# A change to a kernel

A Trainium2 kernel in raw Bass. Each change is traced through the code before it is run; then its result is given, and at the end why.

## The inputs

From the reference program:

~~~python
kernel_name = 'mk_seq_postln_d1_jaxref_r4_20a0b9'
_drawn_inputs = setup_inputs
def setup_inputs(seed: int=0):
    np.random.seed(seed)
    _w = jnp.asarray
    def _L0_attn_setup():
        import jax, jax.numpy as jnp
        import numpy as np
        HIDDEN = 512
        KEY = 512
        EPS = 1e-05
        key = jax.random.key(seed)
        k1, k2, k3 = jax.random.split(key, 3)
        B, S = (4, 512)
        x = jax.random.normal(k1, (B, S, HIDDEN), dtype=jnp.float32)
        bq = 1.0 / np.sqrt(HIDDEN)
        qkv = jax.random.uniform(k2, (HIDDEN, KEY * 3), minval=-bq, maxval=bq, dtype=jnp.float32)
        bo = 1.0 / np.sqrt(KEY)
        o_proj = jax.random.uniform(k3, (KEY, HIDDEN), minval=-bo, maxval=bo, dtype=jnp.float32)
        gamma = jnp.ones((HIDDEN,), dtype=jnp.float32)
        beta = jnp.zeros((HIDDEN,), dtype=jnp.float32)
        return {'x': x, 'qkv': qkv, 'o_proj': o_proj, 'gamma': gamma, 'beta': beta}
    _L0_attn_in = _L0_attn_setup()
    def _L0_ffn_setup():
        import jax, jax.numpy as jnp
        import numpy as np
        TOP_K = 2
        key = jax.random.key(seed)
        ks = jax.random.split(key, 5)
        B, S, D, INTER, E = (4, 512, 512, 512, 8)
        x = jax.random.normal(ks[0], (B, S, D), dtype=jnp.float32)
        w1 = jax.random.normal(ks[1], (INTER, D), dtype=jnp.float32) * (1.0 / np.sqrt(D))
        w3 = jax.random.normal(ks[2], (INTER, INTER), dtype=jnp.float32) * (1.0 / np.sqrt(INTER))
        w2 = jax.random.normal(ks[3], (D, INTER), dtype=jnp.float32) * (1.0 / np.sqrt(INTER))
        wr = jax.random.normal(ks[4], (E, D), dtype=jnp.float32) * (1.0 / np.sqrt(D))
        return {'x': x, 'w1': w1, 'w3': w3, 'w2': w2, 'wr': wr}
    _L0_ffn_in = _L0_ffn_setup()
    _d = {'L0_attn_x': _L0_attn_in['x'], 'L0_attn_qkv': _L0_attn_in['qkv'], 'L0_attn_o_proj': _L0_attn_in['o_proj'], 'L0_attn_gamma': _L0_attn_in['gamma'], 'L0_attn_beta': _L0_attn_in['beta'], 'L0_ffn_w1': _L0_ffn_in['w1'], 'L0_ffn_w3': _L0_ffn_in['w3'], 'L0_ffn_w2': _L0_ffn_in['w2'], 'L0_ffn_wr': _L0_ffn_in['wr']}
    _x0 = _d['L0_attn_x']
    _d['L0_attn_x'] = jax.random.normal(jax.random.fold_in(jax.random.key(seed), 1), (4, 2048, 512), dtype=_x0.dtype)
    del _x0
    return _d
def setup_inputs(seed=0):
    import zlib
    import numpy as np
    out = dict(_drawn_inputs(seed))
    spreads = {'L0_attn_gamma': (1.0, 0.6), 'L0_attn_beta': (0.0, 0.504)}
    factors = {'L0_attn_qkv': 3.067, 'L0_attn_o_proj': 2.912, 'L0_ffn_w1': 8.0, 'L0_ffn_wr': 8.0}
    for name, (base, spread) in spreads.items():
        noise = np.random.default_rng([zlib.crc32(name.encode()), seed]).standard_normal(out[name].shape)
        drawn = base * np.exp(spread * noise) if base else spread * noise
        out[name] = jnp.asarray(drawn.astype(out[name].dtype))
    for name, factor in factors.items():
        out[name] = (out[name] * factor).astype(out[name].dtype)
    return out
~~~

## The kernel

This version passes the check below. Parts that the changes do not touch are left out, as marked.

~~~python
from contextlib import ExitStack
import concourse.bass as bass
from concourse import mybir
from concourse.alu_op_type import AluOpType as ALU
F32 = mybir.dt.float32
F32R = mybir.dt.float32r
BF16 = mybir.dt.bfloat16
U32 = mybir.dt.uint32
ACT = mybir.ActivationFunctionType
AX = mybir.AxisListType
P = 128
D = 512
DC = D // P
EPS = 1e-5
MASKED = -3.0e38
E = 8
TOP_K = 2
DMA = 16
def attention_mlp(nc, x, wq_t, wk_t, wv_t, wo, gamma, beta, w1_t, w3_t, w2_t, wr_t, out):
    B, S = 4, x.shape[0] // 4
    TILES = S // P
    GROUP = 4
    GROUPS = TILES // GROUP
    SCALE = float(D) ** -0.5
    def chunks(t):
        return t // GROUP + 1
    def key_start(t, c):
        return GROUP * P * c - (P if c == chunks(t) - 1 and t % GROUP == 0 and t else 0)
    def width(t, c):
        return (key_start(t, c + 1) if c + 1 < chunks(t) else (t + 1) * P) - key_start(t, c)
    SLOTS = 4
    USES = TILES // SLOTS
    ROW_SCALARS = 6 * 8
    BEFORE = [sum(chunks(u) for u in range(t)) for t in range(TILES + 1)]
    CHUNKS = BEFORE[TILES]
    FAR = 2 * GROUP
    P_BLOCK = P * GROUP * P
    p_scratch = nc.dram_tensor("p_scratch", [2 * GROUP * P_BLOCK], F32, kind="Internal").ap()
    x1_scratch = nc.dram_tensor("x1_scratch", [B * S, D], F32, kind="Internal").ap()
    with ExitStack() as whole:
        def sb(name, shape, dt=F32, ctx=whole):
            return ctx.enter_context(nc.sbuf_tensor(name, shape, dt))
        def sem(name):
            return whole.enter_context(nc.semaphore(name))
        psum = whole.enter_context(nc.psum_tensor("psum", [P, 8, 512], F32))
# ... lines 46 to 87 left out
        probs = sb("probs", [P, S], F32, stage01)
        pt_hi = sb("pt_hi", [P, 2, GROUP * P], F32R, stage01)
        turned = ExitStack()
        pt_f = sb("pt_f", [P, 2, GROUP * P], F32, turned)
# ... lines 92 to 95 left out
        ATTN = 6
        XBANK = 7
# ... lines 98 to 101 left out
        PARTS = (slice(0, 1), slice(1, DC))
# ... lines 103 to 118 left out
        v_hi_ready = sem("v_hi_ready")
        v_ready = sem("v_ready")
        scores_ready = sem("scores_ready")
        bias_ready = sem("bias_ready")
        probs_ready = sem("probs_ready")
        probs_turned = sem("probs_turned")
        p_stored = [sem(f"p_stored{c}") for c in range(GROUP)]
        p_loaded = [sem(f"p_loaded{c}") for c in range(GROUP)]
        pt_hi_ready = sem("pt_hi_ready")
        pt_ready = sem("pt_ready")
        pv_done = sem("pv_done")
        res_loaded = [sem(f"res_loaded{i}") for i in range(SLOTS)]
        res_doubled = sem("res_doubled")
# ... lines 132 to 139 left out
        variance_ready = sem("variance_ready")
        rstd_ready = sem("rstd_ready")
        shift_ready = sem("shift_ready")
        own = sem("own")
        PAIRS = TILES // 2
        FIRST_PAIRS = 3
        PEELED = 2
        WARMING = 14
        XUNITS = 4
        def turn_bank(n):
            return TURN0 + n % 2
        TURNS = []
        for t in range(TILES):
            if t < GROUP:
                TURNS.append(("v", t))
            if t % GROUP == GROUP - 1 and t + 1 < TILES:
                TURNS += [("v", t + 1 + j) for j in range(GROUP)]
            if t < FAR:
                TURNS += [("p", t, c) for c in range(chunks(t))]
        def turn_use(t, c):
            return TURNS.index(("p", t, c))
        def v_use(tile):
            return TURNS.index(("v", tile))
        NG = B * S // (GROUP * P)
        stage2 = ExitStack()
# ... lines 165 to 209 left out
        LOGIT = 4
        LOGIT_T = 5
        ACC = 7
        FINAL = 6
# ... lines 214 to 253 left out
        def fold_bank(n):
            return n if n < 7 else 3
        def h2_bank(n):
            return (n + 2) % 4
        def split_product(pe, bank, ws, w_lo, ms, m_lo_, first, last, n=512):
            o = psum[:, bank, 0:n]
            pe.matmul(o, ws, ms, start=first, stop=False, skip_group_check=True)
            pe.matmul(o, w_lo, ms, start=False, stop=False, skip_group_check=True)
            return pe.matmul(o, ws, m_lo_, start=False, stop=last, skip_group_check=True)
        QUADRANTS, LANES = 4, 32
        LOADS = QUADRANTS * DMA
        def load_x1(engine, slot, first_row):
            rows_of = x1_scratch[bass.ds(first_row, GROUP * P), :].rearrange("(t j) (c q i) -> q j c t i", j=LANES, q=QUADRANTS, i=LANES)
            for q in range(QUADRANTS):
                engine.dma_start(x1_in[q * LANES:(q + 1) * LANES, slot].rearrange("j c (t i) -> j c t i", i=LANES),
                                 rows_of[q]).then_inc(x1_loaded[slot], DMA)
        def through_dram(b, t, c):
            tiles_with = [u for u in range(FAR, TILES) if chunks(u) > c]
            return b * len(tiles_with) + tiles_with.index(t) + 1
        def p_rows(t, c):
            at = (t % 2 * GROUP + c) * P_BLOCK
            return p_scratch[at:at + P * width(t, c)]
        block = whole.enter_context(nc.Block())
        start_at_one = [*out_stored, out_ready, shift_ready, xt_ready, affine_ready, probs_turned, pv_done, probs_ready, pt_ready,
                        attn_read, h2_ready, h1_hi_ready, h2_hi_ready, logits_copied]
        @block.sync
        def _(sp):
# ... lines 281 to 290 left out
            def store_p(b, t, c):
                w, at = width(t, c), key_start(t, c)
                sp.wait_ge(probs_ready, 1 + b * CHUNKS + BEFORE[t] + c + 1)
                sp.dma_start(p_rows(t, c).rearrange("(r n) -> r n", n=w), probs[:, at:at + w]).then_inc(p_stored[c], DMA)
            def load_p(b, t, c):
                w, at = width(t, c), key_start(t, c)
                sp.wait_ge(p_stored[c], through_dram(b, t, c) * DMA)
                rows_of = p_rows(t, c).rearrange("(r j k q i) -> q j k r i", j=LANES, k=w // P, q=QUADRANTS, i=LANES)
                for q in range(QUADRANTS):
                    sp.dma_start(probs[q * LANES:(q + 1) * LANES, at:at + w].rearrange("j (k r i) -> j k r i", k=w // P, i=LANES),
                                 rows_of[q]).then_inc(p_loaded[c], DMA)
            def store_x1(b, t):
                sp.wait_ge(x1_ready, b * TILES + t + 1)
                sp.dma_start(x1_scratch[bass.ds(b * S + t * P, P), :], tok[:, t % SLOTS, :]).then_inc(x1_stored[t % SLOTS], DMA)
            def store_out(b, t):
                sp.wait_ge(out_ready, 1 + b * TILES + t + 1)
                sp.dma_start(out[bass.ds(b * S + t * P, P), :], tok[:, t % SLOTS, :]).then_inc(out_stored[t % SLOTS], DMA)
            def tile(b, t, before=True):
                slot = t % SLOTS
                sp.wait_ge(out_stored[slot], 1 + (b * USES + t // SLOTS) * DMA)
                sp.dma_start(tok[:, slot, :], x[bass.ds(b * S + t * P, P), :]).then_inc(res_loaded[slot], DMA)
                if t >= FAR:
                    for c in range(chunks(t)):
                        store_p(b, t, c)
                    for c in range(2):
                        load_p(b, t, c)
                if t >= 2:
                    store_x1(b, t - 2)
                elif before:
                    store_x1(b - 1, TILES + t - 2)
                if t >= 3:
                    store_out(b, t - 3)
                elif before:
                    store_out(b - 1, TILES + t - 3)
                if t >= FAR:
                    for c in range(2, chunks(t)):
                        load_p(b, t, c)
            for t in range(3):
                tile(0, t, before=False)
            with sp.Fori(0, B - 1) as b:
                for t in range(3, TILES):
# ... lines 332 to 334 left out
            for t in range(3, TILES):
                tile(B - 1, t)
            sp.wait_ge(scores_ready, B * CHUNKS)
            for i in range(SLOTS):
                sp.wait_ge(x1_stored[i], 2 * GROUP // SLOTS * DMA)
# ... lines 340 to 345 left out
            for i in range(SLOTS):
                sp.wait_ge(x1_stored[i], B * USES * DMA)
            sp.wait_ge(pv_done, 1 + B * CHUNKS)
            sp.dma_start(w2_sb[:], w2_t.rearrange("(c p) n -> p c n", p=P)).then_inc(w2_loaded, DMA)
            sp.dma_start(rows[:], x1_scratch[0:E, :]).then_inc(rows_loaded, DMA)
# ... lines 351 to 361 left out
        def _(pool):
# ... lines 363 to 383 left out
            def norm_x(b, pair):
                n = b * PAIRS + pair
                pool.wait_ge(x_variance, n + 1)
                scale_and_shift(2, 4, x_rstd, n * 3, x_shift)
            def norm_behind(b, t, a=0, z=2):
                n = b * TILES + t
                pool.wait_ge(variance_ready, n + 1)
                if z == 2:
                    pool.wait_ge(out_ready, 1 + n - 1)
                scale_and_shift(a, z, rstd_ready, n * 3, shift_ready)
            def tile(b, t, last=False, before=True):
                g, k = t // GROUP, t % GROUP
                pool.wait_ge(res_loaded[t % SLOTS], (b * USES + t // SLOTS + 1) * DMA)
                y = tok[:, t % SLOTS, :]
                pool.tensor_tensor(y, y, y, ALU.add).then_inc(res_doubled, 1)
                if k == 3 and g + 2 < GROUPS:
                    norm_x(b, 2 * (g + 2))
                if k == 3 and g + 2 == GROUPS and not last:
                    norm_x(b + 1, 0)
                if t:
                    norm_behind(b, t - 1, z=2 if before or t > 1 else 1)
                elif before:
                    norm_behind(b - 1, TILES - 1)
                if t == TILES - 1 and not last:
                    norm_x(b + 1, 2)
                if k == 0 and g + 1 < GROUPS:
                    norm_x(b, 2 * (g + 1) + 1)
                if t == TILES - 2 and not last:
                    norm_x(b + 1, 1)
            def batch(b, last):
                for t in range(PEELED, TILES):
                    tile(b, t, last)
                if not last:
                    for t in range(PEELED):
                        tile(b + 1, t)
# ... lines 419 to 424 left out
            batch(B - 1, True)
            pool.wait_ge(scores_ready, B * CHUNKS)
            for buffer in (wr_s, gates_s, h2_hi, h2_lo):
                pool.memset(buffer[:].bitcast(F32), 0.0).then_inc(zeros_ready, 1)
            pool.wait_ge(pv_done, 1 + B * CHUNKS)
            pool.memset(fold_rows[:], 0.0).then_inc(fold_memset, 1)
            pool.wait_ge(fold_memset, 1)
# ... lines 432 to 441 left out
            def exp(i):
                pool.wait_ge(logits_shifted, i + 1)
                pool.tensor_tensor(expo[:], euler[:], shifted[:], ALU.pow).then_inc(exp_ready, 1)
# ... lines 445 to 451 left out
        def _(act):
            def weights_to_hi(pair, chunks_=range(DC)):
                for c in chunks_:
                    for i in (2 * pair, 2 * pair + 1):
                        act.wait_ge(weights_loaded[i][min(c, 1)], DMA)
                        act.activation(raw_hi[i][:, c, :], raw[i][:, c, :], ACT.Copy).then_inc(weights_hi, 1)
            def fold_to_hi(pair):
                for n in range(pair * DC, (pair + 1) * DC):
                    act.wait_ge(fold_done, n + 1)
                    act.activation((m_hi, wvo_hi)[pair][:, n % DC, :], psum[:, fold_bank(n), :], ACT.Copy).then_inc(fold_hi, 1)
            def load_x(b, pair):
                for slot in range(2):
                    act.dma_start(xin[:, slot, :], x[bass.ds(b * S + (2 * pair + slot) * P, P), :]).then_inc(x_loaded[slot], DMA)
            def turn_x(b, g, u, more=True):
                n = g * XUNITS + u
                act.wait_ge(xt_ready, 1 + b * (GROUPS * XUNITS) + n)
                act.wait_ge(x_turned, b * (GROUPS * XUNITS) + n + 1)
                for k in range(2):
                    c = 2 * (u % 2) + k
                    last = act.activation(affine[:, 256 * k:256 * (k + 1)], psum[:, XBANK, 256 * k:256 * (k + 1)],
                                          ACT.Identity, bias=beta_sb[:, c:c + 1], scale=gamma_sb[:, c:c + 1])
                last.then_inc(affine_ready, 1)
                if u % 2 == 1 and more:
                    if n // 2 + 1 < TILES // 2:
                        load_x(b, n // 2 + 1)
                    else:
                        load_x(b + 1, 0)
            def project_g(b, g):
                for j in range(DC):
                    act.wait_ge(g_projected, b * (GROUPS * DC) + g * DC + j + 1)
                    act.activation(g_hi[:, j, :], psum[:, j, :], ACT.Copy).then_inc(g_hi_ready, 1)
            def normalise(slot, o, y):
                return act.activation(o, y, ACT.Identity, bias=shift[:, slot:slot + 1], scale=rstd[:, slot:slot + 1])
            def norm_x(b, pair):
                act.wait_ge(x_shift, b * PAIRS + pair + 1)
                normalise(2, xin[:, 0, :], xin[:, 0, :])
                normalise(3, xin[:, 1, :], xin[:, 1, :]).then_inc(x_normed, 1)
# ... lines 489 to 495 left out
                    act.wait_ge(x1_stored[slot], (b * USES + (t - 1) // SLOTS + 1) * DMA)
                    y = tok[:, slot, :]
                    normalise(1, y, y).then_inc(out_ready, 1)
            def project_v(b, tile):
                act.wait_ge(v_projected, b * TILES + tile + 1)
                act.activation(v_hi[:, tile, :], psum[:, turn_bank(v_use(tile)), :], ACT.Copy).then_inc(v_hi_ready, 1)
            def exp(b, t, c):
                if c == 0:
                    act.wait_ge(bias_ready, b * TILES + t + 1)
                w, at = width(t, c), key_start(t, c)
                if t:
                    overlap = [u for u in range(chunks(t - 1)) if key_start(t - 1, u) < at + w]
                    act.wait_ge(probs_turned, 1 + b * CHUNKS + BEFORE[t - 1] + overlap[-1] + 1)
                act.activation(probs[:, at:at + w], psum[:, c, 0:w], ACT.Exp, bias=bias[:, t % 2:t % 2 + 1],
                               scale=SCALE, accum_out=sums4[:, t % 2, c:c + 1]).then_inc(probs_ready, 1)
            def exp_first(b):
                act.wait_ge(bias_ready, (b + 1) * TILES + 1)
                act.wait_ge(probs_turned, 1 + b * CHUNKS + BEFORE[TILES - 1] + 1)
                w = width(0, 0)
                act.activation(probs[:, 0:w], psum[:, 0, 0:w], ACT.Exp, bias=bias[:, 0:1],
                               scale=SCALE, accum_out=sums4[:, 0, 0:1]).then_inc(probs_ready, 1)
            def turn_probs(b, t, c):
                n = BEFORE[t] + c
                act.wait_ge(probs_turned, 1 + b * CHUNKS + n + 1)
                act.wait_ge(pv_done, 1 + b * CHUNKS + max(n - 1, 0))
                w = width(t, c)
                turned_ = pt_f[:, n % 2, 0:w] if t >= FAR else psum[:, turn_bank(turn_use(t, c)), 0:w]
                act.activation(pt_hi[:, n % 2, 0:w], turned_, ACT.Copy).then_inc(pt_hi_ready, 1)
            def load_w13(j):
                for n in (j, j + 1):
                    w = (w1_t, w3_t)[n // DC]
                    act.dma_start(xin[:, n % 2, :], w[n % DC * P:(n % DC + 1) * P, :]).then_inc(w13_loaded[n % 2], DMA)
            def split_w13(j):
                for n in (j, j + 1):
                    act.wait_ge(w13_loaded[n % 2], (n // 2 + 1) * DMA)
                    act.activation((w1_hi, w3_hi)[n // DC][:, n % DC, :], xin[:, n % 2, :], ACT.Copy).then_inc(w13_hi, 1)
            def tile(b, t, last=False, before=True):
                g, k = t // GROUP, t % GROUP
                more = g + 1 < GROUPS
                n_next = chunks(t + 1) if t + 1 < TILES else 0
                turn_probs(b, t, 0)
                if more and k == 0:
                    turn_x(b, g + 1, 0)
                if chunks(t) > 1:
                    turn_probs(b, t, 1)
                if more and k == 0:
                    turn_x(b, g + 1, 1)
# ... lines 543 to 548 left out
                if more and k == 1:
                    norm_x(b, 2 * (g + 1) + 1)
                for c in range(max(chunks(t), n_next)):
                    if c >= 2 and c < chunks(t):
                        turn_probs(b, t, c)
                    if more and k == 2 and c == chunks(t) - 1:
                        turn_x(b, g + 1, 3, more=not (last and g + 2 == GROUPS))
                    if c < n_next:
# ... lines 557 to 561 left out
                    if c == 1 and t == TILES - 2 and not last:
                        turn_x(b + 1, 0, 1)
                    if c == 1 and t == TILES - 1 and not last:
                        turn_x(b + 1, 0, 3)
                    if c == 2 and t == TILES - 1 and not last:
                        project_g(b + 1, 0)
                if k == 3 and g + 2 < GROUPS:
                    norm_x(b, 2 * (g + 2))
                if k == 3 and g + 2 == GROUPS and not last:
                    norm_x(b + 1, 0)
                if t and not (t == TILES - 1 and not last):
                    norm_behind(b, t - 1, (0, 1) if before or t > 1 else (0,))
                if t == TILES - 2 and not last:
                    norm_x(b + 1, 1)
# ... lines 576 to 593 left out
                if last and t == TILES - 2:
                    act.wait_ge(scores_ready, B * CHUNKS)
                    act.dma_start(wr_raw[:], wr_t.rearrange("(c p) n -> p c n", p=P)).then_inc(wr_loaded, DMA)
            def batch(b, last):
                for t in range(PEELED, TILES):
                    tile(b, t, last)
                if not last:
                    for t in range(PEELED):
                        tile(b + 1, t)
# ... lines 603 to 626 left out
            def round_x1(i, c):
                act.wait_ge(x1_turned, i * DC + c + 1)
                act.activation(x1t_hi[:, c, :], x1t_f[:, c, :], ACT.Copy).then_inc(x1t_hi_ready, 1)
            def silu(bank, n, hi, done):
                act.activation(act_f[:, n % 2, :], psum[:, bank, :], ACT.Silu)
                act.activation(hi, psum[:, bank, :], ACT.Silu).then_inc(done, 1)
# ... lines 633 to 667 left out
        def _(dve):
            def carry_wait():
                dve.memset(unused[:], 0.0)
# ... lines 671 to 675 left out
                        dve.tensor_tensor(raw_lo[i][:, c, :], raw[i][:, c, :], raw_hi[i][:, c, :], ALU.subtract).then_inc(weights_split, 1)
            def fold_to_lo(pair, blocks=range(DC)):
                hi, lo = ((m_hi, m_lo), (wvo_hi, wvo_lo))[pair]
                for n in [pair * DC + block for block in blocks]:
                    dve.wait_ge(fold_hi, n + 1)
                    dve.tensor_tensor(lo[:, n % DC, :], psum[:, fold_bank(n), :], hi[:, n % DC, :], ALU.subtract).then_inc(fold_split, 1)
            FIRST_OWN = FIRST_PAIRS + 1 + 8
            OWN = PAIRS + TILES + TILES * 3 + (TILES - GROUP)
            count, last_own = [0], [0]
            at_batch = [0]
            def mine(instruction):
                instruction.then_inc(own, 1)
                count[0] += 1
                dve.wait_ge(own, at_batch[0] * OWN + count[0])
            def statistics(rows_of, a, z, requested):
                for s in range(a, z):
# ... lines 692 to 697 left out
            def norm_x(b, pair):
                for s in range(2):
                    dve.wait_ge(x_loaded[s], b * (TILES // 2 * DMA) + (pair + 1) * DMA)
                statistics(lambda s: xin[:, s - 2, :], 2, 4, x_variance)
            def split_x(b, g, u):
                at = (GROUP * g + 2 * (u // 2)) * P
                c = 2 * (u % 2)
                n = b * (GROUPS * XUNITS) + g * XUNITS + u + 1
                value = affine[:].rearrange("p (k n) -> p k n", k=2)
                dve.wait_ge(affine_ready, 1 + n)
                dve.tensor_copy(xt_hi[:, c:c + 2, at:at + 256], value).then_inc(xt_hi_ready, 1)
                dve.wait_ge(xt_hi_ready, n)
                dve.tensor_tensor(xt_lo[:, c:c + 2, at:at + 256], value, xt_hi[:, c:c + 2, at:at + 256],
                                  ALU.subtract).then_inc(xt_ready, 1)
            def split_g(b, g):
                for j in range(DC):
                    dve.wait_ge(g_hi_ready, b * (GROUPS * DC) + g * DC + j + 1)
                    dve.tensor_tensor(g_lo[:, j, :], psum[:, j, :], g_hi[:, j, :], ALU.subtract).then_inc(g_ready, 1)
            def split_v(b, tile):
                dve.wait_ge(v_hi_ready, b * TILES + tile + 1)
                dve.tensor_tensor(v_lo[:, tile, :], psum[:, turn_bank(v_use(tile)), :], v_hi[:, tile, :],
                                  ALU.subtract).then_inc(v_ready, 1)
            def split_probs(b, t, c):
                n, w = BEFORE[t] + c, width(t, c)
                dve.wait_ge(pt_hi_ready, b * CHUNKS + n + 1)
                turned_ = pt_f[:, n % 2, 0:w] if t >= FAR else psum[:, turn_bank(turn_use(t, c)), 0:w]
                dve.tensor_tensor(pt_lo[:, n % 2, 0:w], turned_,
                                  pt_hi[:, n % 2, 0:w], ALU.subtract).then_inc(pt_ready, 1)
            def turn_probs(b, t, c):
                n, w, at = BEFORE[t] + c, width(t, c), key_start(t, c)
                dve.wait_ge(p_loaded[c], through_dram(b, t, c) * LOADS)
                dve.wait_ge(pv_done, 1 + b * CHUNKS + n - 1)
                dve.transpose(pt_f[:, n % 2, 0:w], probs[:, at:at + w]).then_inc(probs_turned, 1)
            def chunk_max(b, t, c):
                dve.wait_ge(scores_ready, b * CHUNKS + BEFORE[t] + c + 1)
                return dve.tensor_reduce((rowmax if chunks(t) == 1 else rowmax4)[:, c:c + 1], psum[:, c, 0:width(t, c)], AX.X, ALU.max)
            def row_bias(b, t):
                mine(chunk_max(b, t, chunks(t) - 1))
                if chunks(t) > 1:
                    mine(dve.tensor_reduce(rowmax[:], rowmax4[:, 0:chunks(t)], AX.X, ALU.max))
                dve.tensor_scalar(bias[:, t % 2:t % 2 + 1], rowmax[:], -SCALE, None, ALU.mult).then_inc(bias_ready, 1)
            def row_sum(b, t):
                dve.wait_ge(probs_ready, 1 + b * CHUNKS + BEFORE[t + 1])
                mine(dve.tensor_reduce(rowsum[:], sums4[:, t % 2, 0:chunks(t)], AX.X, ALU.add))
                mine(dve.reciprocal(rinv[:, t % 2:t % 2 + 1], rowsum[:]))
            def residual(b, t):
                dve.wait_ge(pv_done, 1 + b * CHUNKS + BEFORE[t + 1])
                dve.wait_ge(res_doubled, b * TILES + t + 1)
                y = tok[:, t % SLOTS, :]
# ... lines 747 to 755 left out
            def split_w13(j):
                for n in (j, j + 1):
                    dve.wait_ge(w13_hi, n + 1)
                    dve.tensor_tensor((w1_lo, w3_lo)[n // DC][:, n % DC, :], xin[:, n % 2, :], (w1_hi, w3_hi)[n // DC][:, n % DC, :],
                                      ALU.subtract).then_inc(w13_split, 1)
            def tile(b, t, last=False, before=True):
                g, k = t // GROUP, t % GROUP
                more = g + 1 < GROUPS
                if t:
                    residual(b, t - 1)
                early_maxima = range(chunks(t + 1) - 1) if t + 1 < TILES else range(0)
                for c in early_maxima[0:1]:
                    chunk_max(b, t + 1, c)
                if t >= FAR:
                    turn_probs(b, t, 0)
                for c in early_maxima[1:]:
                    chunk_max(b, t + 1, c)
                split_probs(b, t, 0)
                if t >= FAR:
                    turn_probs(b, t, 1)
                if more and k == 0:
                    split_x(b, g + 1, 0)
                if t + 1 < TILES:
                    row_bias(b, t + 1)
                row_sum(b, t)
                if chunks(t) > 1:
                    split_probs(b, t, 1)
                if more and k == 0:
                    split_x(b, g + 1, 1)
                if more and k == 2:
                    split_x(b, g + 1, 2)
                if t == TILES - 2 and not last:
                    split_x(b + 1, 0, 0)
                if t == TILES - 1 and not last:
                    split_x(b + 1, 0, 2)
                if k == 3 and g + 2 < GROUPS:
                    norm_x(b, 2 * (g + 2))
                if k == 3 and g + 2 == GROUPS and not last:
                    norm_x(b + 1, 0)
                if t:
                    norm_behind(b, t - 1, z=2 if before or t > 1 else 1)
                elif before:
                    norm_behind(b - 1, TILES - 1)
                if t + 1 < GROUP:
# ... lines 800 to 802 left out
                if t == TILES - 1 and not last:
                    split_x(b + 1, 0, 3)
                if t == TILES - 1 and last:
                    dve.wait_ge(x1_loaded[0], LOADS)
                    turn_x1(0, 0)
                    turn_x1(0, 1)
                if chunks(t) > 2:
                    if t >= FAR:
                        turn_probs(b, t, 2)
                    split_probs(b, t, 2)
                if t == TILES - 1 and last:
                    turn_x1(0, 2)
                    turn_x1(0, 3)
                if t == TILES - 1 and not last:
                    split_g(b + 1, 0)
                if chunks(t) > 3:
                    if t >= FAR:
                        turn_probs(b, t, 3)
                    split_probs(b, t, 3)
                if t == TILES - 1 and last:
                    split_wr()
                if more and k == 2:
                    split_x(b, g + 1, 3)
                    split_v(b, GROUP * (g + 1))
                    split_g(b, g + 1)
                    for j in range(1, GROUP):
# ... lines 829 to 832 left out
                    norm_x(b + 1, 1)
                from_tile = TILES - 1 - GROUP
                if last and from_tile <= t < TILES - 1:
                    split_w13(2 * (t - from_tile))
            def batch(b, last):
                at_batch[0] = b
                count[0] = FIRST_OWN
                for t in range(PEELED, TILES):
                    tile(b, t, last)
                if last:
                    split_first_x1()
                    residual(b, TILES - 1)
                    norm_behind(b, TILES - 1)
                    last_own[0] = count[0]
                else:
                    row_bias(b + 1, 0)
                    norm_x(b + 1, 2)
                    residual(b, TILES - 1)
                    split_v(b + 1, 0)
                    for t in range(PEELED):
                        tile(b + 1, t)
                    assert count[0] == FIRST_OWN + OWN
            def split_wr():
                dve.wait_ge(zeros_ready, 4)
                dve.wait_ge(wr_loaded, DMA)
                dve.tensor_copy(wr_s[:, :, 0:E], wr_raw[:]).then_inc(wr_hi, 1)
                dve.wait_ge(wr_hi, 1)
                dve.tensor_tensor(wr_s[:, :, E:2 * E], wr_raw[:], wr_s[:, :, 0:E], ALU.subtract).then_inc(wr_split, 1)
            def turn_x1(slot, c):
                dve.transpose(x1t_f[:, c, :], x1_in[:, slot, c, :]).then_inc(x1_turned, 1)
            def split_first_x1():
                for c in range(DC):
                    dve.wait_ge(x1t_hi_ready, c + 1)
                    dve.tensor_tensor(x1t_lo[:, c, :], x1t_f[:, c, :], x1t_hi[:, c, :], ALU.subtract).then_inc(x1t_ready, 1)
# ... lines 867 to 881 left out
            norm_x(0, 2)
            split_g(0, 0)
            row_bias(0, 0)
            split_v(0, 0)
            for t in range(PEELED):
                tile(0, t, before=False)
            assert count[0] == FIRST_OWN
            with dve.Fori(0, B - 1) as b:
                batch(b, False)
            batch(B - 1, True)
            dve.wait_ge(iota_ready, 1)
            ROUTE = 15
            def group(i, last, parity, loads):
                count = [0]
                def mine(instruction):
                    instruction.then_inc(rown, 1)
                    count[0] += 1
                    dve.wait_ge(rown, i * ROUTE + count[0])
                def spread(a):
                    return a.unsqueeze(2).to_broadcast([P, GROUP, E])
                def split_x1(c):
                    dve.wait_ge(x1t_hi_ready, (i + 1) * DC + c + 1)
                    dve.tensor_tensor(x1t_lo[:, c, :], x1t_f[:, c, :], x1t_hi[:, c, :], ALU.subtract).then_inc(x1t_ready, 1)
                def split_h2(n):
                    dve.wait_ge(h2_hi_ready, 1 + i * 4 + n + 1)
                    dve.tensor_tensor(h2_lo[:, n % 2, :], act_f[:, n % 2, :], h2_hi[:, n % 2, :], ALU.subtract).then_inc(h2_ready, 1)
                def split_h1(n):
                    dve.wait_ge(h1_hi_ready, 1 + i * 4 + n + 1)
                    dve.tensor_tensor(h1_lo[:, n, :], act_f[:, n % 2, :], h1_hi[:, n, :], ALU.subtract).then_inc(h1_ready, 1)
# ... lines 911 to 984 left out
        def _(pe):
# ... lines 986 to 996 left out
            def turn_x(b, g, u):
                n = g * XUNITS + u
                if u % 2 == 0:
                    pe.wait_ge(x_normed, b * (TILES // 2) + n // 2 + 1)
                pe.wait_ge(affine_ready, 1 + b * (GROUPS * XUNITS) + n)
                for k in range(2):
                    c = 2 * (u % 2) + k
                    for tile in range(2):
                        at = 256 * k + P * tile
                        last = pe.transpose(psum[:, XBANK, at:at + P], xin[:, tile, c * P:(c + 1) * P], ident[:])
                last.then_inc(x_turned, 1)
            def project_g(b, g, first=False):
                pe.wait_ge(probs_ready, 1 + b * CHUNKS + BEFORE[GROUP * g])
                at = slice(GROUP * g * P, GROUP * (g + 1) * P)
                for half in range(2):
                    pe.wait_ge(xt_ready, 1 + b * (GROUPS * XUNITS) + g * XUNITS + 3 + half)
                    for j in range(DC):
                        if first and half == 0 and j in (0, DC - 1):
                            pe.wait_ge(fold_split, (1 if j == 0 else 2) * DC)
                        cols = slice(j * P, (j + 1) * P)
                        for c in (2 * half, 2 * half + 1):
                            last = split_product(pe, j, m_hi[:, c, cols], m_lo[:, c, cols],
                                                 xt_hi[:, c, at], xt_lo[:, c, at], c == 0, c == DC - 1)
                        if half == 1:
                            last.then_inc(g_projected, 1)
            def project_v(b, tile):
                n = v_use(tile)
                free_turn_bank(b, n)
                at = slice(tile * P, (tile + 1) * P)
                for c in range(DC):
                    last = split_product(pe, turn_bank(n), xt_hi[:, c, at], xt_lo[:, c, at],
                                         wvo_hi[:, c, :], wvo_lo[:, c, :], c == 0, c == DC - 1)
                last.then_inc(v_projected, 1)
            def free_turn_bank(b, n):
                if n < 2:
                    pe.wait_ge(pt_ready, 1 + b * CHUNKS)
                elif TURNS[n - 2][0] == "v":
                    pe.wait_ge(v_ready, b * TILES + TURNS[n - 2][1] + 1)
                else:
                    _, t, c = TURNS[n - 2]
                    pe.wait_ge(pt_ready, 1 + b * CHUNKS + BEFORE[t] + c + 1)
            def score(b, t, c):
                pe.wait_ge(probs_ready, 1 + b * CHUNKS + (min(BEFORE[t - 1] + c + 1, BEFORE[t]) if t else 0))
                w = width(t, c)
                q = slice(t % GROUP * P, (t % GROUP + 1) * P)
                keys = slice(key_start(t, c), key_start(t, c) + w)
                for k in range(DC):
                    if c == 0 and t % GROUP == 0:
                        pe.wait_ge(g_ready, b * (GROUPS * DC) + (t // GROUP) * DC + k + 1)
                    last = split_product(pe, c, g_hi[:, k, q], g_lo[:, k, q], xt_hi[:, k, keys], xt_lo[:, k, keys],
                                         k == 0, k == DC - 1, w)
                    if k == 0 and c == chunks(t) - 1:
                        pe.matmul(psum[:, c, w - P:w], ident_bf[:], mask_bf[:], start=False, stop=False, skip_group_check=True)
                last.then_inc(scores_ready, 1)
            def turn_probs(b, t, c):
                if t >= FAR:
                    return
                n = turn_use(t, c)
                pe.wait_ge(probs_ready, 1 + b * CHUNKS + BEFORE[t] + c + 1)
                free_turn_bank(b, n)
                for k in range(width(t, c) // P):
                    last = pe.transpose(psum[:, turn_bank(n), k * P:(k + 1) * P],
                                        probs[:, key_start(t, c) + k * P:key_start(t, c) + (k + 1) * P], ident[:])
                last.then_inc(probs_turned, 1)
            def attend(b, t, c):
                n = BEFORE[t] + c
                if c == 0:
                    pe.wait_ge(attn_read, 1 + b * TILES + t)
                    if t < GROUP or t % GROUP == 0:
                        pe.wait_ge(v_ready, b * TILES + (t + 1 if t < GROUP else t + GROUP))
                pe.wait_ge(pt_ready, 1 + b * CHUNKS + n + 1)
                blocks = width(t, c) // P
                for k in range(blocks):
                    at = slice(k * P, (k + 1) * P)
                    key = key_start(t, c) // P + k
                    last = split_product(pe, ATTN, pt_hi[:, n % 2, at], pt_lo[:, n % 2, at], v_hi[:, key, :], v_lo[:, key, :],
                                         key == 0, c == chunks(t) - 1 and k == blocks - 1)
                last.then_inc(pv_done, 1)
            def tile(b, t, last=False, before=True):
                g, k = t // GROUP, t % GROUP
                more = g + 1 < GROUPS
                if t + 1 < TILES:
                    for c in range(chunks(t + 1) - 1):
                        score(b, t + 1, c)
                turn_probs(b, t, 0)
                if more and k == 0:
                    turn_x(b, g + 1, 0)
                if t + 1 < TILES:
                    score(b, t + 1, chunks(t + 1) - 1)
                if more and k == 0:
                    turn_x(b, g + 1, 1)
                if more and k == 2:
                    turn_x(b, g + 1, 2)
                if t == TILES - 2 and not last:
                    turn_x(b + 1, 0, 0)
                if t == TILES - 1 and not last:
                    turn_x(b + 1, 0, 2)
                if t + 1 < GROUP:
                    project_v(b, t + 1)
                for c in range(chunks(t)):
                    if c + 1 < chunks(t):
                        turn_probs(b, t, c + 1)
                    if more and k == 2 and c == chunks(t) - 1:
                        turn_x(b, g + 1, 3)
                    if c == 1 and t == TILES - 2 and not last:
                        turn_x(b + 1, 0, 1)
                    if c == 1 and t == TILES - 1 and not last:
                        turn_x(b + 1, 0, 3)
                    attend(b, t, c)
                    if c == 1 and t == TILES - 1 and not last:
                        project_g(b + 1, 0)
                    if c == 2 and t == TILES - 1 and not last:
                        score(b + 1, 0, 0)
                if more and k == 2:
                    project_v(b, GROUP * (g + 1))
                    project_g(b, g + 1)
                    for j in range(1, GROUP):
                        project_v(b, GROUP * (g + 1) + j)
            def batch(b, last):
                for t in range(PEELED, TILES):
                    tile(b, t, last)
                if not last:
                    project_v(b + 1, 0)
                    for t in range(PEELED):
                        tile(b + 1, t)
            pe.wait_ge(consts_ready, 3)
# ... lines 1123 to 1146 left out
            def gate(i, n, before=False):
                if n == 0:
                    pe.wait_ge(gates_ready, 2 * i + 2)
                pe.wait_ge(h2_ready, 1 + i * 4 + (0 if before else n + 1))
                pe.matmul(psum[:, ACC, :], gates_s[:, n, :], h2_hi[:, n % 2, :], start=False, stop=False, skip_group_check=True)
                pe.matmul(psum[:, ACC, :], gates_s[:, n, :], h2_lo[:, n % 2, :], start=False, stop=False, skip_group_check=True).then_inc(gated, 1)
            def group(i):
# ... lines 1154 to 1183 left out
                gate(i, 2)
            pe.wait_ge(probs_ready, 1 + B * CHUNKS)
            pe.wait_ge(zeros_ready, 4)
            pe.matmul(psum[:, ACC, :], gates_s[:, 0, :], h2_hi[:, 0, :], start=True, stop=False, skip_group_check=True)
# ... lines 1188 to 1206 left out
def kernel(L0_attn_x, L0_attn_qkv, L0_attn_o_proj, L0_attn_gamma, L0_attn_beta, L0_ffn_w1, L0_ffn_w3, L0_ffn_w2, L0_ffn_wr):
# ... lines 1208 to 1227 left out
    args = [nc.dram_tensor(k, a.shape, mybir.dt.from_np(a.dtype), kind="ExternalInput").ap() for k, a in arrays.items()]
    out = nc.dram_tensor("out_dram", arrays["in_x"].shape, F32, kind="ExternalOutput").ap()
# ... lines 1230 to 1233 left out
~~~

## The check

Each version is built for the chip and then run in the instruction-level simulator with its race detector on. The run must end, and the outputs must be finite and agree with the reference within bounds. A version can fail by a data race, a semaphore race, a deadlock, NaN or inf, wrong values, a read of memory that it has not written, or a refusal by the build. The simulator fills memory that was never written with NaN and refuses most reads of bytes that still belong to an earlier tile.

## Change 1, to the kernel above

~~~diff
--- before.py
+++ after.py
@@ -33,7 +33,7 @@
     ROW_SCALARS = 6 * 8
     BEFORE = [sum(chunks(u) for u in range(t)) for t in range(TILES + 1)]
     CHUNKS = BEFORE[TILES]
-    FAR = 2 * GROUP
+    FAR = range(2 * GROUP, TILES - 1)
     P_BLOCK = P * GROUP * P
     p_scratch = nc.dram_tensor("p_scratch", [2 * GROUP * P_BLOCK], F32, kind="Internal").ap()
     x1_scratch = nc.dram_tensor("x1_scratch", [B * S, D], F32, kind="Internal").ap()
@@ -143,7 +143,7 @@
         own = sem("own")
         PAIRS = TILES // 2
         FIRST_PAIRS = 3
-        PEELED = 2
+        PEELED = 2 * GROUP
         WARMING = 14
         XUNITS = 4
         def turn_bank(n):
@@ -154,7 +154,7 @@
                 TURNS.append(("v", t))
             if t % GROUP == GROUP - 1 and t + 1 < TILES:
                 TURNS += [("v", t + 1 + j) for j in range(GROUP)]
-            if t < FAR:
+            if t not in FAR:
                 TURNS += [("p", t, c) for c in range(chunks(t))]
         def turn_use(t, c):
             return TURNS.index(("p", t, c))
@@ -268,7 +268,7 @@
                 engine.dma_start(x1_in[q * LANES:(q + 1) * LANES, slot].rearrange("j c (t i) -> j c t i", i=LANES),
                                  rows_of[q]).then_inc(x1_loaded[slot], DMA)
         def through_dram(b, t, c):
-            tiles_with = [u for u in range(FAR, TILES) if chunks(u) > c]
+            tiles_with = [u for u in FAR if chunks(u) > c]
             return b * len(tiles_with) + tiles_with.index(t) + 1
         def p_rows(t, c):
             at = (t % 2 * GROUP + c) * P_BLOCK
@@ -309,7 +309,7 @@
                 slot = t % SLOTS
                 sp.wait_ge(out_stored[slot], 1 + (b * USES + t // SLOTS) * DMA)
                 sp.dma_start(tok[:, slot, :], x[bass.ds(b * S + t * P, P), :]).then_inc(res_loaded[slot], DMA)
-                if t >= FAR:
+                if t in FAR:
                     for c in range(chunks(t)):
                         store_p(b, t, c)
                     for c in range(2):
@@ -322,7 +322,7 @@
                     store_out(b, t - 3)
                 elif before:
                     store_out(b - 1, TILES + t - 3)
-                if t >= FAR:
+                if t in FAR:
                     for c in range(2, chunks(t)):
                         load_p(b, t, c)
             for t in range(3):
@@ -519,7 +519,7 @@
                 act.wait_ge(probs_turned, 1 + b * CHUNKS + n + 1)
                 act.wait_ge(pv_done, 1 + b * CHUNKS + max(n - 1, 0))
                 w = width(t, c)
-                turned_ = pt_f[:, n % 2, 0:w] if t >= FAR else psum[:, turn_bank(turn_use(t, c)), 0:w]
+                turned_ = pt_f[:, n % 2, 0:w] if t in FAR else psum[:, turn_bank(turn_use(t, c)), 0:w]
                 act.activation(pt_hi[:, n % 2, 0:w], turned_, ACT.Copy).then_inc(pt_hi_ready, 1)
             def load_w13(j):
                 for n in (j, j + 1):
@@ -533,7 +533,8 @@
                 g, k = t // GROUP, t % GROUP
                 more = g + 1 < GROUPS
                 n_next = chunks(t + 1) if t + 1 < TILES else 0
-                turn_probs(b, t, 0)
+                if t != TILES - 1:
+                    turn_probs(b, t, 0)
                 if more and k == 0:
                     turn_x(b, g + 1, 0)
                 if chunks(t) > 1:
@@ -565,6 +566,8 @@
                         turn_x(b + 1, 0, 3)
                     if c == 2 and t == TILES - 1 and not last:
                         project_g(b + 1, 0)
+                if t == TILES - 2:
+                    turn_probs(b, TILES - 1, 0)
                 if k == 3 and g + 2 < GROUPS:
                     norm_x(b, 2 * (g + 2))
                 if k == 3 and g + 2 == GROUPS and not last:
@@ -679,9 +682,8 @@
                 for n in [pair * DC + block for block in blocks]:
                     dve.wait_ge(fold_hi, n + 1)
                     dve.tensor_tensor(lo[:, n % DC, :], psum[:, fold_bank(n), :], hi[:, n % DC, :], ALU.subtract).then_inc(fold_split, 1)
-            FIRST_OWN = FIRST_PAIRS + 1 + 8
             OWN = PAIRS + TILES + TILES * 3 + (TILES - GROUP)
-            count, last_own = [0], [0]
+            count, first_own, last_own = [0], [0], [0]
             at_batch = [0]
             def mine(instruction):
                 instruction.then_inc(own, 1)
@@ -720,7 +722,7 @@
             def split_probs(b, t, c):
                 n, w = BEFORE[t] + c, width(t, c)
                 dve.wait_ge(pt_hi_ready, b * CHUNKS + n + 1)
-                turned_ = pt_f[:, n % 2, 0:w] if t >= FAR else psum[:, turn_bank(turn_use(t, c)), 0:w]
+                turned_ = pt_f[:, n % 2, 0:w] if t in FAR else psum[:, turn_bank(turn_use(t, c)), 0:w]
                 dve.tensor_tensor(pt_lo[:, n % 2, 0:w], turned_,
                                   pt_hi[:, n % 2, 0:w], ALU.subtract).then_inc(pt_ready, 1)
             def turn_probs(b, t, c):
@@ -766,12 +768,13 @@
                 early_maxima = range(chunks(t + 1) - 1) if t + 1 < TILES else range(0)
                 for c in early_maxima[0:1]:
                     chunk_max(b, t + 1, c)
-                if t >= FAR:
+                if t in FAR:
                     turn_probs(b, t, 0)
                 for c in early_maxima[1:]:
                     chunk_max(b, t + 1, c)
-                split_probs(b, t, 0)
-                if t >= FAR:
+                if t != TILES - 1:
+                    split_probs(b, t, 0)
+                if t in FAR:
                     turn_probs(b, t, 1)
                 if more and k == 0:
                     split_x(b, g + 1, 0)
@@ -788,6 +791,10 @@
                     split_x(b + 1, 0, 0)
                 if t == TILES - 1 and not last:
                     split_x(b + 1, 0, 2)
+                if t in FAR:
+                    for c in range(2, chunks(t)):
+                        turn_probs(b, t, c)
+                        split_probs(b, t, c)
                 if k == 3 and g + 2 < GROUPS:
                     norm_x(b, 2 * (g + 2))
                 if k == 3 and g + 2 == GROUPS and not last:
@@ -806,19 +813,17 @@
                     dve.wait_ge(x1_loaded[0], LOADS)
                     turn_x1(0, 0)
                     turn_x1(0, 1)
-                if chunks(t) > 2:
-                    if t >= FAR:
-                        turn_probs(b, t, 2)
+                if chunks(t) > 2 and t not in FAR:
                     split_probs(b, t, 2)
                 if t == TILES - 1 and last:
                     turn_x1(0, 2)
                     turn_x1(0, 3)
                 if t == TILES - 1 and not last:
                     split_g(b + 1, 0)
-                if chunks(t) > 3:
-                    if t >= FAR:
-                        turn_probs(b, t, 3)
+                if chunks(t) > 3 and t not in FAR:
                     split_probs(b, t, 3)
+                if t == TILES - 2:
+                    split_probs(b, TILES - 1, 0)
                 if t == TILES - 1 and last:
                     split_wr()
                 if more and k == 2:
@@ -836,7 +841,7 @@
                     split_w13(2 * (t - from_tile))
             def batch(b, last):
                 at_batch[0] = b
-                count[0] = FIRST_OWN
+                count[0] = first_own[0]
                 for t in range(PEELED, TILES):
                     tile(b, t, last)
                 if last:
@@ -851,7 +856,7 @@
                     split_v(b + 1, 0)
                     for t in range(PEELED):
                         tile(b + 1, t)
-                    assert count[0] == FIRST_OWN + OWN
+                    assert count[0] == first_own[0] + OWN
             def split_wr():
                 dve.wait_ge(zeros_ready, 4)
                 dve.wait_ge(wr_loaded, DMA)
@@ -885,7 +890,7 @@
             split_v(0, 0)
             for t in range(PEELED):
                 tile(0, t, before=False)
-            assert count[0] == FIRST_OWN
+            first_own[0] = count[0]
             with dve.Fori(0, B - 1) as b:
                 batch(b, False)
             batch(B - 1, True)
@@ -1049,7 +1054,7 @@
                         pe.matmul(psum[:, c, w - P:w], ident_bf[:], mask_bf[:], start=False, stop=False, skip_group_check=True)
                 last.then_inc(scores_ready, 1)
             def turn_probs(b, t, c):
-                if t >= FAR:
+                if t in FAR:
                     return
                 n = turn_use(t, c)
                 pe.wait_ge(probs_ready, 1 + b * CHUNKS + BEFORE[t] + c + 1)
@@ -1078,7 +1083,8 @@
                 if t + 1 < TILES:
                     for c in range(chunks(t + 1) - 1):
                         score(b, t + 1, c)
-                turn_probs(b, t, 0)
+                if t != TILES - 1:
+                    turn_probs(b, t, 0)
                 if more and k == 0:
                     turn_x(b, g + 1, 0)
                 if t + 1 < TILES:
@@ -1096,6 +1102,8 @@
                 for c in range(chunks(t)):
                     if c + 1 < chunks(t):
                         turn_probs(b, t, c + 1)
+                    elif t == TILES - 2:
+                        turn_probs(b, TILES - 1, 0)
                     if more and k == 2 and c == chunks(t) - 1:
                         turn_x(b, g + 1, 3)
                     if c == 1 and t == TILES - 2 and not last:
~~~

### Trace

1. Hunks in order.
   - `FAR` changes from 8 to `range(8, 15)`, so tile 15 leaves the DRAM route.
   - `PEELED` goes from 2 to 8.
   - `TURNS` gains `("p", 15, 0..3)`.
   - `through_dram` counts over `FAR`. Its semaphores are `p_stored[c]` and `p_loaded[c]`.
   - sync: store_p/load_p are skipped for tile 15.
   - ACT: `turned_` picks PSUM for tile 15. `turn_probs(15,0)` moves to the end of tile 14.
   - DVE: `FIRST_OWN` becomes `first_own[0]`. `split_probs(15,0)` moves to tile 14. For far tiles, chunks 2 and 3 are turned and split earlier.
   - PE: `turn_probs` returns only for `t in FAR`. `turn_probs(15,0)` moves before `attend(14,3)`.

2. Constants. TILES=16 and chunks(t)=t//4+1. BEFORE[7]=10, [8]=12, [12]=24, [14]=32, [15]=36, and CHUNKS=40.

3. DRAM counts. For c=0..2, tiles 8..14 take part: 7 per batch. For c=3, tiles 12..14: 3 per batch. Stores per batch are 7,7,7,3 and the waits use the same lists. In batch 1, tile 8, c=0, the wait is (7+1)*16 on `p_stored[0]` and 8*64 on `p_loaded[0]`. Counts agree.

4. `TURNS`. v0 p0 v1 p1 v2 p2 v3 v4..v7 take 0..10, p3 is 11, tiles 4..6 are 12..17, v8..v11 are 18..21, tile 7 is 22,23, v12..v15 are 24..27, and tile 15 is 28..31. The length is 32, even, so bank parity carries over to the next batch. `turn_probs(15,0)` waits for v14 (`v_ready` 16b+15). Index 30 waits `pt_ready` 1+40b+37, which is `split_probs(15,0)`, now in DVE tile 14. The next batch's index 0 waits `pt_ready` 1+40(b+1), which is every split of this batch. Are the turn banks free for stage 2? `attend(15,3)` waits for pt_ready 1+40b+40, and PE matmuls start and complete in program order, so later PE writes follow the last read. Bank reuse holds.

5. `PEELED=8`. Does a peeled tile 2..7 in the last batch need `last=True`? The printed uses of `last` sit at t=10, 11, 14, 15 or `from_tile`=11 and later. Parts of ACT and DVE `tile` are left out and are not guessed at. The DVE count starts at `first_own[0]`, taken after the prologue. A loop trip then issues tiles 8..15, `row_bias(b+1,0)`, `norm_x`, `residual` and tiles 0..7: the same full period as before, so OWN and the assert still match. `first_own[0]` is set before `batch` first runs.

6. DVE block moved earlier, tile 14. `turn_probs(14,2)` needs `p_loaded[2]`; sync first does `store_x1(12)` and `store_out(11)`, whose producers belong to tiles 13 and earlier. `split_probs(14,2)` needs ACT's copy, which comes after ACT's `turn_x(b+1,0,1)`. That one needs `xt_ready` for unit 0 only, and DVE's `split_x(b+1,0,0)` is in front of the moved block. No cycle appears. Likewise at t=10, ACT `turn_x(...,3)` follows its `turn_probs(10,2)`.

7. Deadlock around (15,0). PE waits `probs_ready` 1+40b+37, which is `exp(15,0)`. In printed ACT order it is the c=0 trip of tile 14 (the exp call itself is left out, but `c < n_next` gates it). ACT `turn_probs(15,0)` waits `pv_done` 1+40b+35, that is `attend(14,2)`, which PE issues before it turns (15,0). DVE `split_probs(15,0)` follows. No cycle.

8. `probs` bytes. `exp_first` waits `probs_turned` 1+40b+37 before writing `probs[:,0:128]`, and `exp(15,c)` waits for tile 14's overlapping chunk, assuming the count identifies the turn. Does it?

9. `probs_turned` is one counter read by position. DVE increments it for tiles 8..14, PE for the rest. The handover 7→8: DVE `turn_probs(8,0)` waits `pv_done` 1+40b+11, i.e. `attend(7,0)`, and PE issues `turn_probs(7,1)` before `attend(7,0)`. Ordered.

10. The new handover 14→15. The required order is DVE (14,2) → count 35, DVE (14,3) → 36, PE (15,0) → 37 (plus 1+40b). What does PE have behind it at `elif t == TILES - 2: turn_probs(b, TILES - 1, 0)`? The call sits in the trip c=3, before `attend(14,3)`. The last `pt_ready` wait is in `attend(14,2)`: 1+40b+35, produced by `split_probs(14,2)`. On DVE the loop runs `turn_probs(14,2)`, `split_probs(14,2)`, `turn_probs(14,3)`, `split_probs(14,3)`. So that wait covers DVE only up to the split of chunk 2; the transpose of chunk 3 comes after it.

11. Do the other waits of PE's turn cover DVE (14,3)? `probs_ready` 37 comes from `exp(15,0)`, which waited `probs_turned` 33, since `overlap` for at+w=512 holds only u=0. ACT reaches `turn_probs(14,3)` two trips later. `free_turn_bank(b,28)` waits `v_ready` for tile 14, produced back in tile 10. `score(15,3)` waits `probs_ready` 36, all of tile 14's exps, not their turns. None reaches it.

12. Does DVE wait for something that reverses the order? `turn_probs(14,3)` waits `p_loaded[3]` and `pv_done` 1+40b+34, i.e. `attend(14,1)`. Neither mentions PE's (15,0). The two increments, DVE (14,3) and PE (15,0), are unordered.

13. Who can be misled? ACT `turn_probs(14,3)` waits `probs_turned` 1+40b+36 and then copies `pt_f[:, 1, :]`. With (14,2) at 35, PE's (15,0) alone meets 36 while the DVE transpose may still be writing or waiting on its DMA. `exp(15,3)` waits the same value before overwriting `probs[:,1536:]`, which that transpose reads. So a wait can be met by either of two increments, already in batch 0. On typical timing DVE would be first, because `attend(14,2)` spends twelve matmuls, so the values may come out right; the order is still not established.

14. The remaining new order: `pt_ready`, `pt_hi_ready` and `pv_done` each keep one incrementing engine with n rising 35, 36, 37. Clean.

15. Forecast. Counts, bank parity, peeling and progress hold. The unproved order is `probs_turned`, shared by DVE's (14,3) and PE's (15,0). ACT's wait for 1+40b+36 can be met by the wrong one. It is present on every run as a missing order, and a memory race on `pt_f` or `probs` would be its consequence. A semaphore race is expected first.

Verdict before the run: it fails with a semaphore race (chance of passing: 7 in 100).

### Result

The version failed with a semaphore race.

~~~text
SemaphoreRace: Activation (I-2330) waits for semaphore $133 probs_turned >= 37, which can be met by DVE (I-4078) (incremented it to 37) and also by PE (I-7272) (incremented it to 38): on hardware the wait may pass after either.
~~~

## Trying a fix

Steps 10 to 13 found it. In batch 0 Activation's `probs_turned >= 37` is `turn_probs(14,3)`; DVE's increment to 37 is (14,3), PE's to 38 is (15,0). PE must wait for DVE's count before turning, which keeps the turn ahead of `attend(14,3)`.

~~~diff
--- before.py
+++ after.py
@@ -1104,4 +1104,5 @@
                         turn_probs(b, t, c + 1)
                     elif t == TILES - 2:
+                        pe.wait_ge(probs_turned, 1 + b * CHUNKS + BEFORE[TILES - 1])
                         turn_probs(b, TILES - 1, 0)
                     if more and k == 2 and c == chunks(t) - 1:
~~~

PE's increment for (15,0) now follows a wait that counts DVE's (14,3), so neither Activation's turn nor `exp(15,3)` can be misled. The new risk is a cycle, but DVE's transpose needs `p_loaded[3]` and `attend(14,1)`, and the split before it needs only work that PE has already issued. The 7 to 8 handover is ordered by `pv_done`. A fault hidden in the left-out parts of the longer peel remains possible; a pass is likelier. Chance of passing: 85 in 100.

The patched version passed the check.

The pass confirms that PE's wait for 1+40b+36 cures the race in the simulator; no chip ran it. It gives up PE's freedom to turn (15,0) before DVE finishes (14,3).

The message does not settle that the wait "is `turn_probs(14,3)`": `exp(15,3)` waits for the same count. Nor is it so that "PE must wait" there: turning (15,0) after `attend(14,3)`, which waits for DVE's split of (14,3), would also give the order (not run). The split of (14,2) does not need only PE's work: it also needs ACT's copy. PE is past that split at the new wait, because `attend(14,2)` waits for it. The rest of the try's no-cycle argument partly rests on left-out lines.

## Why change 1 failed

A wait for a count is sound when each increment it did not count is ordered after the wait, or after the increments that it counted; (15,0) was neither. Before the change DVE turned both tiles 14 and 15, so its own order protected this place.

The Trainium skill's architecture page says that the engines run in parallel and synchronize only through semaphores. On a chip the failing version could therefore let ACT copy `pt_f[:, 1, :]` early or overwrite `probs[:, 1536:]` before it is transposed (not run; usual timing may hide it).

The trace in hindsight. The forecast was right; steps 10 to 13 decided it. Step 11 has one false phrase: ACT reaches `turn_probs(14,3)` "two trips later"; from c=0 to c=3 is three trips, which leaves the finding intact.

The recounted TURNS indices, `BEFORE` values and DRAM counts hold. Step 7's position for `exp(15,0)` and step 5's reading of `last` rest partly on left-out lines. The pass with unchanged `PEELED`, `TURNS` and `first_own` supports steps 3 to 7 in the simulator. Step 13's second victim, `exp(15,3)`, is the same fault, and the patched version's one wait orders the increments for it too.

To carry over. When a change gives some increments of a shared counting semaphore to another engine, check at each handover that the new engine's first increment is ordered, directly or through other semaphores, after the old engine's last one, or after every wait that does not count it. An order behind an earlier chunk's increment is not enough.
